# A change to a kernel

A Trainium2 kernel in raw Bass. Each change is traced through the code before it is run; then its result is given, and at the end why.

## The inputs

From the reference program:

~~~python
kernel_name = 'mk_adj_preln_d2_adj_r2_777e24'
~~~

The reference program's inputs, by name, type and shape:

~~~text
x: float32 [128, 128, 512]
adj: float32 [128, 128]
L0_gnn_W_lang: float32 [512, 512]
L0_gnn_W_grav: float32 [512, 512]
L0_gnn_W_V: float32 [512, 512]
L0_gnn_W_O: float32 [512, 512]
L0_gnn_gate_logit: float32 []
L0_gnn_log_sigma: float32 []
L1_gnn_bias: float32 [512]
~~~

## The kernel

This version passes the check below. Lines that stand in the diff are not repeated here, as marked.

~~~python
from contextlib import ExitStack
import concourse.bass as bass
from concourse import mybir
ALU = mybir.AluOpType
ACT = mybir.ActivationFunctionType
AX = mybir.AxisListType
F32 = mybir.dt.float32
F32R = mybir.dt.float32r
P = 128
GB = 4
SLOTS = 3
BANKS = 4
EPS_LN = 1e-5
EPS = 1e-8
def gnn_pair(nc, x, adj, w_lang, w_grav, w_v, w_o, gate_logit, log_sigma, bias, out):
    B, N, D = x.shape
    assert N == P and B % GB == 0 and D % P == 0 and D <= 512 and D // P == GB
    C = D // P
    NG = B // GB
    TRI = [(a, c) for a in range(C) for c in range(a + 1)]
    SUM, DIFF, SQ, DIFF4, VAR_IN, NEG_MEAN, VAR_BETWEEN, VAR, RSTD, SHIFT = range(10)
    LN_STEPS = 10
    RN_STEPS = 3
    blk = {ac: n for n, ac in enumerate(TRI)}
    G_USES = 2 * C
    SETUP = C + 2 * C + C
    PER = G_USES + GB + 2 * GB + GB
    def first_use(i):
        return GB + SETUP + PER * i
    HI_SETUP = 3 * C
    HI_PER = G_USES + 2 * GB
    def first_hi(i):
        return GB + HI_SETUP + HI_PER * i
    x_g = x.rearrange("(g b) n d -> g n b d", b=GB)
    out_g = out.rearrange("(g b) n d -> g b n d", b=GB)
    with ExitStack() as ctx:
        def sb(name, shape, dt=F32):
            return ctx.enter_context(nc.sbuf_tensor(name, shape, dt))
        def sem(name):
            return ctx.enter_context(nc.semaphore(name))
        x_ring = sb("x_ring", [P, SLOTS, GB, D])
        h = sb("h", [P, GB, D])
        hT = [sb(f"hT_{s}", [P, C, GB, P], F32R) for s in ("hi", "lo")]
        y = [sb(f"y_{s}", [P, C, GB, 2, P], F32R) for s in ("hi", "lo")]
        Lw = [sb(f"Lw_{s}", [P, 2, len(TRI), P], F32R) for s in ("hi", "lo")]
        MT = [sb(f"MT_{s}", [P, C, D], F32R) for s in ("hi", "lo")]
        v = [sb(f"v_{s}", [P, GB, D], F32R) for s in ("hi", "lo")]
        chain = sb("chain", [P, 4, GB, 2, P])
        P_sb, S, diag, A = (chain[:, n] for n in range(4))
        K = sb("K", [P, GB, P])
# ... lines 51 to 57 stand in the diff
        ident2 = sb("ident2", [P, P])
        off_diag = sb("off_diag", [P, P])
        mask = sb("mask", [P, P])
        adj2 = sb("adj2", [P, P])
        A2 = [sb(f"A2_{s}", [P, P], F32R) for s in ("hi", "lo")]
        bias_sb = sb("bias_sb", [P, D])
        scal = sb("scal", [P, 8])
        gate, lsig, w_l, w_g, egate, sig, sig2, gscale = (scal[:, n:n + 1] for n in range(8))
        w8 = sb("w8", [P, GB, 2])
        bn1 = sb("bn1", [P, GB, 6])
        bn2 = sb("bn2", [P, GB, 6])
        ln1 = sb("ln1", [P, LN_STEPS, GB])
        ln2 = sb("ln2", [P, LN_STEPS, GB])
        neg_half = sb("neg_half", [P, GB])
        quarter = sb("quarter", [P, GB])
        gscale4 = sb("gscale4", [P, GB])
        sq = sb("sq", [P, GB, 2])
        sqc = sb("sqc", [P, GB])
        rn = sb("rn", [P, GB, 2])
        wr = sb("wr", [P, GB, 2])
# ... lines 78 to 84 stand in the diff
        ring = ctx.enter_context(nc.psum_tensor("ring", [P, BANKS, 512], F32))
        p_ps = ctx.enter_context(nc.psum_tensor("p_ps", [P, GB, 2, P], F32))
        r_ps = ctx.enter_context(nc.psum_tensor("r_ps", [P, GB, 2, P], F32))
        kt_ps = r_ps[:, 0:GB // 2].rearrange("p a b m -> p (a b m)").rearrange("p (b m) -> p b m", b=GB)
# ... lines 89 to 95 stand in the diff
        drained = sem("drained")
        hi_ready = sem("hi_ready")
        setup_mm = sem("setup_mm")
        t_done, g_done, p_done, v_done = sem("t_done"), sem("g_done"), sem("p_done"), sem("v_done")
        pt_done, r_done, kt_done, kv_done, l1_done = (
            sem("pt_done"), sem("r_done"), sem("kt_done"), sem("kv_done"), sem("l1_done"))
        h_ready = sem("h_ready")
        p_copied = sem("p_copied")
        exp_done = sem("exp_done")
        tg_ready = sem("tg_ready")
        kt_hi = sem("kt_hi")
        h2_hi = sem("h2_hi")
        bn1_done, bn2_done = sem("bn1_done"), sem("bn2_done")
        s_ready = sem("s_ready")
        sq_ready = sem("sq_ready")
        u_ready = sem("u_ready")
        a_ready = sem("a_ready")
        deg_step = sem("deg_step")
        k_ready = sem("k_ready")
# ... lines 115 to 126 stand in the diff
            def load_x(g):
                sp.dma_start(x_ring[:, bass.ds(g % SLOTS, 1)].rearrange("p s b d -> p (s b) d"),
                             x_g[bass.ds(g, 1)].rearrange("g n b d -> (g n) b d")).then_inc(x_loaded, 16)
            def store_out(g, use):
                for b in range(GB):
                    sp.wait_ge(drained, use + b + 1)
                    sp.dma_start(out_g[bass.ds(g, 1), b].rearrange("g n d -> (g n) d"),
                                 x_out[:, b]).then_inc(out_stored, 16)
            def iteration(i, load=True, store=True, after=True):
                if load:
                    sp.wait_ge(x_loaded, 16 * i + 32)
                    sp.wait_ge(drained, first_use(i) + (G_USES + GB if store else 0))
# ... lines 139 to 153 stand in the diff
            store_out(NG - 1, first_use(NG))
            sp.wait_ge(out_stored, 16 * GB * NG)
        @block.gpsimd
        def _(pool):
            pool.memset(ident[:, :], 0.0).then_inc(ident_set, 1)
            pool.memset(ident2[:, :], 0.0).then_inc(ident_set, 1)
            pool.memset(off_diag[:, :], 1.0).then_inc(ident_set, 1)
            pool.memset(neg_half[:, :], -0.5).then_inc(ident_set, 1)
            pool.memset(quarter[:, :], 0.25).then_inc(ident_set, 1)
            pool.memset(rn[:, :, :], 1.0).then_inc(ident_set, 1)
            pool.wait_ge(ident_set, 6)
            for m, fill in ((ident, 1.0), (ident2, 2.0), (off_diag, 0.0)):
                pool.affine_select(out=m[:, :], in_=m[:, :], compare_op=ALU.not_equal, fill=fill,
                                   base=0, pattern=[[-1, P]], channel_multiplier=1).then_inc(ident_ready, 1)
            def std_factors(g, bn, bn_done, t, step):
                pool.wait_ge(bn_done, GB * g + GB)
                pool.tensor_tensor(t[:, SUM], bn[:, :, 1], bn[:, :, 4], ALU.add).then_inc(step, 1)
                pool.tensor_tensor(t[:, DIFF], bn[:, :, 1], bn[:, :, 4], ALU.subtract).then_inc(step, 1)
                pool.tensor_tensor(t[:, SQ], bn[:, :, 2], bn[:, :, 5], ALU.add).then_inc(step, 1)
                pool.wait_ge(step, LN_STEPS * g + 3)
                pool.tensor_tensor(t[:, DIFF4], t[:, DIFF], quarter[:, :], ALU.mult).then_inc(step, 1)
                pool.tensor_scalar(t[:, VAR_IN], t[:, SQ], 1.0 / D, EPS_LN, ALU.mult, ALU.add).then_inc(step, 1)
                pool.tensor_scalar(t[:, NEG_MEAN], t[:, SUM], -0.5, None, ALU.mult).then_inc(step, 1)
                pool.wait_ge(step, LN_STEPS * g + 4)
                pool.tensor_tensor(t[:, VAR_BETWEEN], t[:, DIFF4], t[:, DIFF], ALU.mult).then_inc(step, 1)
                pool.wait_ge(step, LN_STEPS * g + 7)
                pool.tensor_tensor(t[:, VAR], t[:, VAR_BETWEEN], t[:, VAR_IN], ALU.add).then_inc(step, 1)
                pool.wait_ge(step, LN_STEPS * g + 8)
                pool.tensor_tensor(t[:, RSTD], t[:, VAR], neg_half[:, :], ALU.pow).then_inc(step, 1)
# ... lines 183 to 213 stand in the diff
                pool.tensor_tensor(wr[:, :, :], rn[:, :, :], w8[:, :, :], ALU.mult).then_inc(rn_step, 1)
            def iteration(i, before=True, after=True):
# ... lines 216 to 237 stand in the diff
            act.dma_start(gate, gate_logit.unsqueeze(0).to_broadcast([P, 1])).then_inc(consts_loaded, 16)
            act.dma_start(lsig, log_sigma.unsqueeze(0).to_broadcast([P, 1])).then_inc(consts_loaded, 16)
            act.dma_start(adj_sb[:, :], adj).then_inc(consts_loaded, 16)
            act.dma_start(bias_sb[:, :], bias.unsqueeze(0).to_broadcast([P, D])).then_inc(consts_loaded, 16)
            def apply_norm1(g, wait_free=True):
                act.wait_ge(ln1_step, LN_STEPS * (g + 1))
                if wait_free:
                    act.wait_ge(t_done, GB * g)
                for b in range(GB):
                    xb = x_ring[:, bass.ds(g % SLOTS, 1), b].rearrange("p s d -> p (s d)")
                    act.activation(h[:, b], xb, ACT.Relu, bias=ln1[:, SHIFT, b:b + 1],
                                   scale=ln1[:, RSTD, b:b + 1]).then_inc(h_ready, 1)
            def t_hi(g, b, n):
                act.wait_ge(t_done, GB * g + b + 1)
                act.activation(hT[0][:, :, b], bank(n).rearrange("p (c m) -> p c m", c=C), ACT.Copy)\
                   .then_inc(hi_ready, 1)
            def iteration(i, before=True, after=True):
                n = 0
                if before:
                    act.wait_ge(p_done, GB * i)
                for a in range(C):
                    for l in range(2):
                        act.wait_ge(g_done, G_USES * i + n + 1)
                        act.activation(y[0][:, a, :, l], bank(n).rearrange("p (b m) -> p b m", b=GB), ACT.Copy)\
                           .then_inc(hi_ready, 1)
                        n += 1
                        if before and n == 3:
                            w_g_K_g(i - 1)
                    if before and a == C - 2:
                        kt_copy(i - 1)
                n += GB
                if after:
                    apply_norm1(i + 1)
                if before:
                    act.wait_ge(s_ready, i)
                    act.wait_ge(diag_ready, i)
                for half in range(2):
                    act.wait_ge(p_done, GB * i + 2 * half + 2)
                    act.activation(P_sb[:, 2 * half:2 * half + 2], p_ps[:, 2 * half:2 * half + 2], ACT.Copy)\
# ... lines 277 to 283 stand in the diff
                    n += 1
                    if after:
# ... lines 286 to 296 stand in the diff
                for b in range(GB):
                    e = act.activation(A[:, b, 1], A[:, b, 1], ACT.Exp, bias=gbias[:, b:b + 1], scale=gscale)
# ... lines 299 to 343 stand in the diff
                return t.bitcast(F32)
            def lo(out, ps, hi, n_hi, scale=None):
                dve.wait_ge(hi_ready, n_hi)
                if scale is None:
                    return dve.tensor_tensor(out, ps, part(hi), ALU.subtract)
                return dve.scalar_tensor_tensor(out=out, in0=ps, scalar=scale, in1=part(hi),
                                                op0=ALU.mult, op1=ALU.subtract)
            def t_lo(b, n, n_hi):
# ... lines 352 to 359 stand in the diff
            def similarities(g):
                dve.wait_ge(r_done, g + 1)
                dve.wait_ge(s_ready, g + 1)
                dve.scalar_tensor_tensor(out=A[:, :, 1], in0=S[:, :, 1], scalar=-2.0, in1=r_ps[:, :, 1],
                                         op0=ALU.mult, op1=ALU.add).then_inc(u_ready, 1)
                dve.tensor_tensor(A[:, :, 0], S[:, :, 0], r_ps[:, :, 0], ALU.mult).then_inc(a_ready, 1)
            maskb = mask[:, :].unsqueeze(1).to_broadcast([P, GB, P])
            def mask_l(g):
                dve.wait_ge(a_ready, 3 * g + 1)
                dve.scalar_tensor_tensor(out=A[:, :, 0], in0=A[:, :, 0], scalar=0.0, in1=maskb,
                                         op0=ALU.max, op1=ALU.mult).then_inc(a_ready, 1)
            def mask_g(g):
                dve.wait_ge(exp_done, g + 1)
                dve.scalar_tensor_tensor(out=A[:, :, 1], in0=A[:, :, 1], scalar=1.0, in1=maskb,
                                         op0=ALU.min, op1=ALU.mult).then_inc(a_ready, 1)
            def row_factors(g):
                dve.wait_ge(a_ready, 3 * g + 3)
                dve.tensor_reduce(deg[:, 0], A, AX.X, ALU.add).then_inc(deg_step, 1)
                dve.wait_ge(deg_step, 5 * g + 1)
                dve.tensor_tensor(deg[:, 1], deg[:, 0], rn[:, :, :], ALU.mult).then_inc(deg_step, 1)
                dve.wait_ge(deg_step, 5 * g + 2)
                dve.tensor_scalar(deg[:, 1], deg[:, 1], EPS, None, ALU.max).then_inc(deg_step, 1)
                dve.wait_ge(deg_step, 5 * g + 3)
                dve.reciprocal(deg[:, 2], deg[:, 1]).then_inc(deg_step, 1)
                dve.wait_ge(deg_step, 5 * g + 4)
                dve.tensor_tensor(deg[:, 3], deg[:, 2], wr[:, :, :], ALU.mult).then_inc(deg_step, 1)
            def combine(g):
                dve.wait_ge(tg_ready, g + 1)
                for b in range(GB):
                    e = dve.scalar_tensor_tensor(out=K[:, b], in0=A[:, b, 0], scalar=deg[:, 3, b, 0:1],
                                                 in1=K[:, b], op0=ALU.mult, op1=ALU.add)
                e.then_inc(k_ready, 1)
            def kt_lo(g):
# ... lines 393 to 400 stand in the diff
                    dve.tensor_tensor(x2[:, b], bank(n + b), xb, ALU.add).then_inc(drained, 1)
                def stats(b):
                    dve.wait_ge(drained, use + b + 1)
                    dve.bn_stats(bn2[:, b], x2[:, b]).then_inc(bn2_done, 1)
                add(0)
                for b in range(1, GB):
# ... lines 407 to 416 stand in the diff
                dve.tensor_tensor(x_out[:, b], bank(n), x_out[:, b], ALU.add).then_inc(drained, 1)
            def iteration(i, before=True, after=True):
                n = 0
                hi = first_hi(i)
                for a in range(C):
                    for l in range(2):
                        hi = hi + 1
                        lo(y[1][:, a, :, l], bank(n).rearrange("p (b m) -> p b m", b=GB), y[0][:, a, :, l], hi)\
                            .then_inc(drained, 1 if before or n < G_USES - 1 else 1 + GB)
                        n += 1
                        if before and n == 1:
                            mask_g(i - 1)
                            row_factors(i - 1)
                        if before and n == 3:
                            combine(i - 1)
                        if after and n == 5:
                            x_stats(i + 1)
                    if before and a == C - 2:
                        kt_lo(i - 1)
                if before:
                    residual(i - 1, n, first_use(i) + n)
                n += GB
                for b in range(GB):
                    hi = hi + 1
                    lo(v[1][:, b], bank(n), v[0][:, b], hi).then_inc(drained, 1)
                    n += 1
                    if after:
                        hi = hi + 1
                        t_lo(b, n, hi).then_inc(drained, 1 if before or b < GB - 1 else 1 + GB)
                        n += 1
                    if b == 0:
                        dve.wait_ge(diag_ready, i + 1)
                        if before:
                            dve.wait_ge(r_done, i)
                            dve.wait_ge(rn_step, RN_STEPS * i)
                        dve.tensor_reduce(sq[:, :, :], diag, AX.X, ALU.add).then_inc(sq_ready, 1)
                        dve.wait_ge(sq_ready, 2 * i + 1)
                        dve.tensor_scalar(sqc[:, :], sq[:, :, 0], EPS * EPS, None, ALU.max).then_inc(sq_ready, 1)
# ... lines 455 to 464 stand in the diff
                if before:
                    output(i - 1, 1, n)
                mask_l(i)
# ... lines 468 to 474 stand in the diff
            dve.tensor_tensor(adj2[:, :], adj_sb[:, :], adj_sb[:, :], ALU.mult).then_inc(weights_ready, 1)
            dve.wait_ge(exp_gate, 2)
            dve.tensor_scalar(w_l, egate, 1.0, None, ALU.add).then_inc(scalars, 1)
            dve.tensor_scalar(sig2, sig, sig, -2.0, ALU.mult, ALU.mult).then_inc(scalars, 1)
            dve.wait_ge(scalars, 2)
            dve.reciprocal(w_l, w_l).then_inc(scalars, 1)
            dve.reciprocal(gscale, sig2).then_inc(scalars, 1)
            dve.wait_ge(scalars, 4)
            dve.tensor_scalar(w_g, w_l, -1.0, 1.0, ALU.mult, ALU.add).then_inc(scalars, 1)
            dve.wait_ge(scalars, 5)
# ... lines 485 to 499 stand in the diff
                    for a in range(c, C):
                        e = lo(Lw[1][:, l, blk[a, c]], bank(use)[:, (a - c) * P:(a - c + 1) * P],
# ... lines 502 to 515 stand in the diff
            mask_g(g)
            row_factors(g)
            combine(g)
            kt_lo(g)
# ... lines 520 to 533 stand in the diff
                for c in range(C):
                    mm = pe.transpose(bank(n)[:, c * P:(c + 1) * P], h[:, b, c * P:(c + 1) * P], ident[:, :])
                mm.then_inc(t_done, 1)
            def product(out, terms):
                for k, (lhsT, rhs) in enumerate(terms):
                    mm = pe.matmul(out, lhsT, rhs, start=(k == 0), stop=(k == len(terms) - 1))
                return mm
            def y_block(a, l, n, use):
                free(use)
                product(bank(n), [t for c in range(a + 1) for t in passes(
                    [w[:, l, blk[a, c]] for w in Lw],
                    [w[:, c].rearrange("p b m -> p (b m)") for w in hT])]).then_inc(g_done, 1)
            def transposes_K(g):
                pe.wait_ge(k_ready, g + 1)
                for b in range(GB):
                    mm = pe.transpose(kt_ps[:, b], K[:, b], ident[:, :])
                mm.then_inc(kt_done, 1)
            def k_v(g, b, n, use):
                free(use)
                product(bank(n), passes([w[:, b] for w in KT], [w[:, b] for w in v])).then_inc(kv_done, 1)
            def layer1(g, b, n, use):
                pe.wait_ge(h2_split, GB * g + b + 1)
                free(use)
                product(bank(n), passes([w[:, :] for w in A2], [w[:, b] for w in h2])).then_inc(l1_done, 1)
            def iteration(i, before=True, after=True):
                n, use = 0, first_use(i)
                for a in range(C):
                    for l in range(2):
                        y_block(a, l, n, use + n)
                        n += 1
                    if before and a == C - 2:
                        transposes_K(i - 1)
                if before:
                    pe.wait_ge(kt_split, i)
                    for b in range(GB):
                        k_v(i - 1, b, n + b, use + n + b)
                n += GB
                pe.wait_ge(drained, use + G_USES)
                for b in range(GB):
                    product(p_ps[:, b].rearrange("p l m -> p (l m)"), [t for a in range(C) for t in passes(
                        [w[:, a, b] for w in hT],
                        [w[:, a, b].rearrange("p l m -> p (l m)") for w in y])]).then_inc(p_done, 1)
                for b in range(GB):
                    free(use + n)
                    product(bank(n), [t for c in range(C) for t in passes(
                        [w[:, c, b] for w in hT], [w[:, c] for w in MT])]).then_inc(v_done, 1)
                    n += 1
                    if b == 1:
                        pe.wait_ge(p_copied, 2 * i + 2)
                        for k in range(2 * GB):
                            mm = pe.transpose(p_ps[:, k // 2, k % 2], P_sb[:, k // 2, k % 2], ident[:, :])
                        mm.then_inc(pt_done, 1)
                    if after:
                        transposes_h(i + 1, b, n, use + n)
                        n += 1
                pe.wait_ge(rn_step, RN_STEPS * (i + 1))
                for k in range(2 * GB):
                    b, l = k // 2, k % 2
                    src = (rn, sq)[l][:, b, l:l + 1].to_broadcast([P, P])
                    mm = pe.transpose(r_ps[:, b, l], src, ident[:, :])
                mm.then_inc(r_done, 1)
# ... lines 595 to 628 stand in the diff
            use = first_use(g) + PER - GB
            transposes_K(g)
            pe.wait_ge(kt_split, NG)
            for b in range(GB):
                k_v(g, b, b, use + b)
            for b in range(GB):
                layer1(g, b, b, use + GB + b)
_INS = ["x", "adj", "L0_gnn_W_lang", "L0_gnn_W_grav", "L0_gnn_W_V", "L0_gnn_W_O",
        "L0_gnn_gate_logit", "L0_gnn_log_sigma", "L1_gnn_bias"]
def kernel(**inputs):
    import numpy as np
    import concourse.bacc as bacc
    from concourse.bass_utils import run_bass_kernel_spmd
    nc = bacc.Bacc("TRN2", target_bir_lowering=False, num_devices=1)
    arrays, args = {}, []
    for name in _INS:
        a = np.ascontiguousarray(inputs[name])
        if a.ndim == 0:
            a = a.reshape(1)
        arrays[f"in_{name}"] = a
        args.append(nc.dram_tensor(f"in_{name}", a.shape, mybir.dt.from_np(a.dtype), kind="ExternalInput").ap())
    out = nc.dram_tensor("out", arrays["in_x"].shape, F32, kind="ExternalOutput").ap()
    gnn_pair(nc, *args, out)
    r = run_bass_kernel_spmd(nc, [arrays], core_ids=[0])
    return r.results[0]["out"]
~~~

## The check

Each version is built for the chip and then run in the instruction-level simulator with its race detector on. The run must end, and the outputs must be finite and agree with the reference within bounds. A version can fail by a data race, a semaphore race, a deadlock, NaN or inf, wrong values, a read of memory that it has not written, or a refusal by the build. The simulator fills memory that was never written with NaN and refuses most reads of bytes that still belong to an earlier tile.

## Change 1, to the kernel above

~~~diff
--- before.py
+++ after.py
@@ -51,7 +51,7 @@
         KT = [sb(f"KT_{s}", [P, GB, P], F32R) for s in ("hi", "lo")]
         x2 = sb("x2", [P, GB, D])
         x_out = sb("x_out", [P, GB, D])
-        xh2 = sb("xh2", [P, GB, D])
+        h2f = sb("h2f", [P, GB, D])
         h2 = [sb(f"h2_{s}", [P, GB, D], F32R) for s in ("hi", "lo")]
         adj_sb = sb("adj_sb", [P, P])
         ident = sb("ident", [P, P])
@@ -78,7 +78,7 @@
         gbias = sb("gbias", [P, GB])
         deg = sb("deg", [P, 4, GB, 2])
         raw_l = x2[:, :, :]
-        raw_g = xh2[:, :, :]
+        raw_g = h2f[:, :, :]
         raw_v = x_ring[:, SLOTS - 1]
         raw_o = chain[:, 0:2].rearrange("p a b l m -> p (a b l m)").rearrange("p (c n) -> p c n", c=C)
         w_oT = chain[:, 2:4].rearrange("p a b l m -> p (a b l m)").rearrange("p (c n) -> p c n", c=C)
@@ -89,7 +89,7 @@
         def bank(use):
             return ring[:, use % BANKS]
         x_loaded, consts_loaded = sem("x_loaded"), sem("consts_loaded")
-        w_loaded = [sem(f"w_loaded_{s}") for s in ("o", "l", "g", "v")]
+        w_loaded = [sem(f"w_loaded_{s}") for s in ("lang", "grav", "o", "v")]
         out_stored = sem("out_stored")
         ident_set, ident_ready = sem("ident_set"), sem("ident_ready")
         exp_gate, scalars, weights_ready, a2_hi = sem("exp_gate"), sem("scalars"), sem("weights_ready"), sem("a2_hi")
@@ -115,12 +115,15 @@
         kt_split = sem("kt_split")
         h2_split = sem("h2_split")
         ln1_step, ln2_step = sem("ln1_step"), sem("ln2_step")
-        xh2_ready = sem("xh2_ready")
+        h2_done = sem("h2_done")
         x2b_ready = sem("x2b_ready")
         diag_ready = sem("diag_ready")
         rn_step = sem("rn_step")
         def passes(hi_lo_lhs, hi_lo_rhs):
             return [(hi_lo_lhs[0], hi_lo_rhs[0]), (hi_lo_lhs[0], hi_lo_rhs[1]), (hi_lo_lhs[1], hi_lo_rhs[0])]
+        def wait_for(eng, sem, count):
+            if not isinstance(count, int) or count > 0:
+                eng.wait_ge(sem, count)
         block = ctx.enter_context(nc.Block())
         @block.sync
         def _(sp):
@@ -139,15 +142,15 @@
                     load_x(i + 2)
                 if store:
                     store_out(i - 1, first_use(i) + PER - GB * (1 if after else 2))
+            for raw, w, loaded in ((raw_l, w_lang, w_loaded[0]), (raw_g, w_grav, w_loaded[1]),
+                                   (raw_o, w_o, w_loaded[2]), (raw_v, w_v, w_loaded[3])):
+                sp.dma_start(raw, w.rearrange("(c p) n -> p c n", p=P)).then_inc(loaded, 16)
             load_x(0)
-            sp.dma_start(raw_o, w_o.rearrange("(c p) n -> p c n", p=P)).then_inc(w_loaded[0], 16)
-            sp.dma_start(raw_l, w_lang.rearrange("(c p) n -> p c n", p=P)).then_inc(w_loaded[1], 16)
-            sp.dma_start(raw_g, w_grav.rearrange("(c p) n -> p c n", p=P)).then_inc(w_loaded[2], 16)
-            sp.dma_start(raw_v, w_v.rearrange("(c p) n -> p c n", p=P)).then_inc(w_loaded[3], 16)
             sp.wait_ge(x_loaded, 16)
             load_x(1)
             iteration(0, store=False)
-            with sp.Fori(1, NG - 2) as i:
+            iteration(1)
+            with sp.Fori(2, NG - 2) as i:
                 iteration(i)
             iteration(NG - 2, load=False)
             iteration(NG - 1, load=False, after=False)
@@ -183,31 +186,28 @@
                 pool.wait_ge(step, LN_STEPS * g + 9)
                 pool.tensor_tensor(t[:, SHIFT], t[:, NEG_MEAN], t[:, RSTD], ALU.mult).then_inc(step, 1)
             def norm1(g):
-                if not isinstance(g, int) or g:
-                    pool.wait_ge(h_ready, GB * g)
+                wait_for(pool, h_ready, GB * g)
                 std_factors(g, bn1, bn1_done, ln1, ln1_step)
             def add_bias(g, b):
+                if b == 0:
+                    wait_for(pool, out_stored, 16 * GB * g)
+                pool.wait_ge(bn2_done, GB * g + b + 1)
                 pool.tensor_tensor(x_out[:, b], x2[:, b], bias_sb[:, :], ALU.add).then_inc(x2b_ready, 1)
             def norm2(g):
                 std_factors(g, bn2, bn2_done, ln2, ln2_step)
-                pool.wait_ge(out_stored, 16 * GB * g)
-                pool.wait_ge(h2_split, GB * g)
-                pool.wait_ge(ln2_step, LN_STEPS * g + LN_STEPS)
-                add_bias(g, 0)
-                for b in range(GB):
-                    pool.tensor_scalar(xh2[:, b], x2[:, b], ln2[:, RSTD, b:b + 1], ln2[:, SHIFT, b:b + 1],
-                                       ALU.mult, ALU.add).then_inc(xh2_ready, 1)
+            def h2_lo(g, b):
+                pool.wait_ge(h2_hi, GB * g + b + 1)
+                pool.tensor_tensor(h2[1][:, b], h2f[:, b], h2[0][:, b].bitcast(F32), ALU.subtract)\
+                    .then_inc(h2_split, 1)
             def diagonal(g):
                 pool.wait_ge(p_copied, 2 * g + 2)
-                if not isinstance(g, int) or g:
-                    pool.wait_ge(sq_ready, 2 * g)
+                wait_for(pool, sq_ready, 2 * g)
                 two_i = ident2[:, :].unsqueeze(1).to_broadcast([P, 2 * GB, P])
                 pool.tensor_tensor(diag.rearrange("p b l m -> p (b l) m"),
                                    P_sb.rearrange("p b l m -> p (b l) m"), two_i, ALU.mult).then_inc(diag_ready, 1)
             def row_norms(g):
                 pool.wait_ge(sq_ready, 2 * g + 2)
-                if not isinstance(g, int) or g:
-                    pool.wait_ge(k_ready, g)
+                wait_for(pool, k_ready, g)
                 pool.tensor_tensor(rn[:, :, 0], sqc[:, :], neg_half[:, :], ALU.pow).then_inc(rn_step, 1)
                 pool.tensor_tensor(gbias[:, :], sq[:, :, 1], gscale4[:, :], ALU.mult).then_inc(rn_step, 1)
                 pool.wait_ge(rn_step, RN_STEPS * g + 2)
@@ -216,22 +216,30 @@
                 if after:
                     norm1(i + 1)
                 if before:
+                    for b in range(GB // 2):
+                        add_bias(i - 1, b)
                     norm2(i - 1)
                 diagonal(i)
+                if before:
+                    h2_lo(i - 1, 0)
                 row_norms(i)
                 if before:
                     for b in range(1, GB):
+                        h2_lo(i - 1, b)
+                    for b in range(GB // 2, GB):
                         add_bias(i - 1, b)
-            pool.wait_ge(ident_ready, 3)
             norm1(0)
             pool.wait_ge(scalars, 10)
             pool.wait_ge(consts_loaded, 16 * 4)
             iteration(0, before=False)
-            with pool.Fori(1, NG - 1) as i:
+            iteration(1)
+            with pool.Fori(2, NG - 1) as i:
                 iteration(i)
             iteration(NG - 1, after=False)
             norm2(NG - 1)
-            for b in range(1, GB):
+            for b in range(GB):
+                h2_lo(NG - 1, b)
+            for b in range(GB):
                 add_bias(NG - 1, b)
         @block.scalar
         def _(act):
@@ -277,7 +285,6 @@
                        .then_inc(p_copied, 1)
                 if before:
                     act.wait_ge(kv_done, GB * i)
-                    act.wait_ge(l1_done, GB * (i - 1))
                 for b in range(GB):
                     act.wait_ge(v_done, GB * i + b + 1)
                     act.activation(v[0][:, b], bank(n), ACT.Copy).then_inc(hi_ready, 1)
@@ -286,11 +293,20 @@
                         t_hi(i + 1, b, n)
                         n += 1
                     if before:
-                        h2_copy(i - 1, b)
+                        for q in range(2 * b, 2 * b + 2):
+                            (h2_full if q < GB else h2_copy)(i - 1, q % GB)
                 exponentials(i)
+            def h2_full(g, b):
+                if b == 0:
+                    act.wait_ge(ln2_step, LN_STEPS * (g + 1))
+                    wait_for(act, h2_split, GB * g)
+                act.activation(h2f[:, b], x2[:, b], ACT.Relu, bias=ln2[:, SHIFT, b:b + 1],
+                               scale=ln2[:, RSTD, b:b + 1]).then_inc(h2_done, 1)
             def h2_copy(g, b):
-                act.wait_ge(xh2_ready, GB * g + b + 1)
-                act.activation(h2[0][:, b], xh2[:, b], ACT.Relu).then_inc(h2_hi, 1)
+                act.wait_ge(h2_done, GB * g + b + 1)
+                if b == 0:
+                    wait_for(act, l1_done, GB * g)
+                act.activation(h2[0][:, b], h2f[:, b], ACT.Copy).then_inc(h2_hi, 1)
             def exponentials(g):
                 act.wait_ge(u_ready, g + 1)
                 act.wait_ge(rn_step, RN_STEPS * (g + 1))
@@ -299,45 +315,48 @@
                 e.then_inc(exp_done, 1)
             def w_g_K_g(g):
                 act.wait_ge(deg_step, 5 * g + 5)
-                act.wait_ge(kt_done, g)
+                wait_for(act, kt_done, g)
                 for b in range(GB):
                     e = act.activation(K[:, b], A[:, b, 1], ACT.Copy, scale=deg[:, 3, b, 1:2])
                 e.then_inc(tg_ready, 1)
             def kt_copy(g):
                 act.wait_ge(kt_done, g + 1)
-                act.wait_ge(kv_done, GB * g)
+                wait_for(act, kv_done, GB * g)
                 act.activation(KT[0][:, :, :], kt_ps, ACT.Copy).then_inc(kt_hi, 1)
-            act.wait_ge(x_loaded, 16)
-            apply_norm1(0, wait_free=False)
             act.wait_ge(consts_loaded, 16 * 4)
             act.activation(egate, gate, ACT.Exp, scale=-1.0).then_inc(exp_gate, 1)
             act.activation(sig, lsig, ACT.Exp).then_inc(exp_gate, 1)
-            for b in range(GB):
-                t_hi(0, b, b)
+            use = 0
+            for l in range(2):
+                for c in range(C):
+                    act.wait_ge(setup_mm, use + 1)
+                    for a in range(c, C):
+                        e = act.activation(Lw[0][:, l, blk[a, c]], bank(use)[:, (a - c) * P:(a - c + 1) * P],
+                                           ACT.Copy, scale=0.5 if a == c else 1.0)
+                    e.then_inc(hi_ready, 1)
+                    use += 1
             act.wait_ge(weights_ready, 1)
             act.activation(A2[0][:, :], adj2[:, :], ACT.Copy).then_inc(a2_hi, 1)
-            done = C
-            for l in range(2):
-                for c in range(C):
-                    done += 1
-                    act.wait_ge(setup_mm, done)
-                    for a in range(c, C):
-                        e = act.activation(Lw[0][:, l, blk[a, c]], bank(GB + done - 1)[:, (a - c) * P:(a - c + 1) * P],
-                                           ACT.Copy, scale=0.5 if a == c else 1.0)
-                    e.then_inc(hi_ready, 1)
+            apply_norm1(0, wait_free=False)
+            use += C
             for c in range(C):
-                done += 1
-                act.wait_ge(setup_mm, done)
-                act.activation(MT[0][:, c], bank(GB + done - 1), ACT.Copy).then_inc(hi_ready, 1)
+                act.wait_ge(setup_mm, use + 1)
+                act.activation(MT[0][:, c], bank(use), ACT.Copy).then_inc(hi_ready, 1)
+                use += 1
+            for b in range(GB):
+                t_hi(0, b, use + b)
             iteration(0, before=False)
-            with act.Fori(1, NG - 1) as i:
+            iteration(1)
+            with act.Fori(2, NG - 1) as i:
                 iteration(i)
             iteration(NG - 1, after=False)
             w_g_K_g(NG - 1)
             kt_copy(NG - 1)
-            act.wait_ge(l1_done, GB * (NG - 1))
-            for b in range(GB):
-                h2_copy(NG - 1, b)
+            for b in range(GB):
+                h2_full(NG - 1, b)
+                if b:
+                    h2_copy(NG - 1, b - 1)
+            h2_copy(NG - 1, GB - 1)
         @block.vector
         def _(dve):
             def part(t):
@@ -352,8 +371,7 @@
                 return lo(hT[1][:, :, b], bank(n).rearrange("p (c m) -> p c m", c=C), hT[0][:, :, b], n_hi)
             def x_stats(g):
                 dve.wait_ge(x_loaded, 16 * g + 16)
-                if not isinstance(g, int) or g:
-                    dve.wait_ge(ln1_step, LN_STEPS * g)
+                wait_for(dve, ln1_step, LN_STEPS * g)
                 for b in range(GB):
                     xb = x_ring[:, bass.ds(g % SLOTS, 1), b].rearrange("p s d -> p (s d)")
                     dve.bn_stats(bn1[:, b], xb).then_inc(bn1_done, 1)
@@ -393,8 +411,8 @@
                 dve.wait_ge(kt_hi, g + 1)
                 dve.tensor_tensor(KT[1][:, :, :], kt_ps, part(KT[0][:, :, :]), ALU.subtract).then_inc(kt_split, 1)
             def residual(g, n, use):
-                dve.wait_ge(xh2_ready, GB * g)
-                dve.wait_ge(x2b_ready, GB * g)
+                wait_for(dve, h2_done, GB * g)
+                wait_for(dve, x2b_ready, GB * g)
                 def add(b):
                     xb = x_ring[:, bass.ds(g % SLOTS, 1), b].rearrange("p s d -> p (s d)")
                     dve.wait_ge(kv_done, GB * g + b + 1)
@@ -407,10 +425,6 @@
                     add(b)
                     stats(b - 1)
                 stats(GB - 1)
-            def h2_lo(g, b):
-                dve.wait_ge(h2_hi, GB * g + b + 1)
-                dve.scalar_tensor_tensor(out=h2[1][:, b], in0=xh2[:, b], scalar=0.0, in1=part(h2[0][:, b]),
-                                         op0=ALU.max, op1=ALU.subtract).then_inc(h2_split, 1)
             def output(g, b, n):
                 dve.wait_ge(l1_done, GB * g + b + 1)
                 dve.wait_ge(x2b_ready, GB * g + b + 1)
@@ -455,10 +469,7 @@
                     if b == 1:
                         dve.wait_ge(pt_done, i + 1)
                         dve.tensor_tensor(S, p_ps[:, :, :, :], P_sb, ALU.add).then_inc(s_ready, 1)
-                    if before and b >= 1:
-                        h2_lo(i - 1, b - 1)
-                if before:
-                    h2_lo(i - 1, GB - 1)
+                if before:
                     output(i - 1, 0, n)
                     n += 1
                 similarities(i)
@@ -468,7 +479,6 @@
                 if before:
                     output(i - 1, 2, n + 1)
                     output(i - 1, 3, n + 2)
-            x_stats(0)
             dve.wait_ge(ident_ready, 3)
             dve.wait_ge(consts_loaded, 16 * 4)
             dve.tensor_tensor(mask[:, :], adj_sb[:, :], off_diag[:, :], ALU.mult)
@@ -485,15 +495,7 @@
             for b in range(GB):
                 dve.tensor_copy(w8[:, b], scal[:, 2:4]).then_inc(scalars, 1)
             dve.tensor_copy(gscale4[:, :], gscale.to_broadcast([P, GB])).then_inc(scalars, 1)
-            hi = 0
-            for b in range(GB):
-                hi += 1
-                t_lo(b, b, hi).then_inc(drained, 1)
-            use = GB
-            for c in range(C):
-                dve.wait_ge(setup_mm, c + 1)
-                dve.tensor_copy(w_oT[:, c], bank(use)).then_inc(drained, 1)
-                use += 1
+            use, hi = 0, 0
             for l in range(2):
                 for c in range(C):
                     hi += 1
@@ -502,14 +504,23 @@
                                Lw[0][:, l, blk[a, c]], hi, 0.5 if a == c else 1.0)
                     e.then_inc(drained, 1)
                     use += 1
+            x_stats(0)
+            for c in range(C):
+                dve.wait_ge(setup_mm, use + 1)
+                dve.tensor_copy(w_oT[:, c], bank(use)).then_inc(drained, 1)
+                use += 1
             for c in range(C):
                 hi += 1
                 lo(MT[1][:, c], bank(use), MT[0][:, c], hi).then_inc(drained, 1)
                 use += 1
             dve.wait_ge(a2_hi, 1)
             dve.tensor_tensor(A2[1][:, :], adj2[:, :], part(A2[0][:, :]), ALU.subtract).then_inc(weights_ready, 1)
+            for b in range(GB):
+                hi += 1
+                t_lo(b, use + b, hi).then_inc(drained, 1)
             iteration(0, before=False)
-            with dve.Fori(1, NG - 1) as i:
+            iteration(1)
+            with dve.Fori(2, NG - 1) as i:
                 iteration(i)
             iteration(NG - 1, after=False)
             g = NG - 1
@@ -520,14 +531,11 @@
             use = first_use(g) + PER - GB
             residual(g, 0, use)
             for b in range(GB):
-                h2_lo(g, b)
-            for b in range(GB):
                 output(g, b, b)
         @block.tensor
         def _(pe):
             def free(use):
-                if not isinstance(use, int) or use >= BANKS:
-                    pe.wait_ge(drained, use - BANKS + 1)
+                wait_for(pe, drained, use - BANKS + 1)
             def transposes_h(g, b, n, use):
                 pe.wait_ge(h_ready, GB * g + b + 1)
                 free(use)
@@ -595,34 +603,37 @@
                 if before:
                     for b in range(GB):
                         layer1(i - 1, b, n + b, use + n + b)
+            use = 0
+            for l, raw in enumerate((raw_l, raw_g)):
+                pe.wait_ge(w_loaded[l], 16)
+                for c in range(C):
+                    free(use)
+                    product(bank(use)[:, 0:D - c * P],
+                            [(raw[:, e, c * P:(c + 1) * P], raw[:, e, c * P:D]) for e in range(C)])\
+                        .then_inc(setup_mm, 1)
+                    use += 1
+            pe.wait_ge(w_loaded[2], 16)
             pe.wait_ge(ident_ready, 3)
-            for b in range(GB):
-                transposes_h(0, b, b, b)
-            use = GB
-            pe.wait_ge(w_loaded[0], 16)
             for c in range(C):
                 free(use)
                 for r in range(C):
                     mm = pe.transpose(bank(use)[:, r * P:(r + 1) * P], raw_o[:, r, c * P:(c + 1) * P], ident[:, :])
                 mm.then_inc(setup_mm, 1)
                 use += 1
-            for l, raw in enumerate((raw_l, raw_g)):
-                pe.wait_ge(w_loaded[1 + l], 16)
-                for c in range(C):
-                    free(use)
-                    product(bank(use)[:, 0:D - c * P],
-                            [(raw[:, e, c * P:(c + 1) * P], raw[:, e, c * P:D]) for e in range(C)])\
-                        .then_inc(setup_mm, 1)
-                    use += 1
             pe.wait_ge(w_loaded[3], 16)
+            pe.wait_ge(drained, use)
             for c in range(C):
                 free(use)
                 product(bank(use), [(raw_v[:, e, c * P:(c + 1) * P], w_oT[:, e]) for e in range(C)])\
                     .then_inc(setup_mm, 1)
                 use += 1
+            for b in range(GB):
+                transposes_h(0, b, use, use)
+                use += 1
             pe.wait_ge(weights_ready, 2)
             iteration(0, before=False)
-            with pe.Fori(1, NG - 1) as i:
+            iteration(1)
+            with pe.Fori(2, NG - 1) as i:
                 iteration(i)
             iteration(NG - 1, after=False)
             g = NG - 1
~~~

### Trace

**Step 1. Hunks in order.**
- `xh2` becomes `h2f`, same shape; `raw_g` aliases it. `w_loaded` is reordered to lang, grav, o, v. `xh2_ready` becomes `h2_done`. `wait_for` skips constant counts of 0 or below.
- SP: weights load before `load_x(0)`, and `iteration(1)` is peeled on every engine.
- Pool: `add_bias` waits on `out_stored` and `bn2_done`; `norm2` keeps only `std_factors`; `h2_lo` moves here from Vector; the `ident_ready` wait goes.
- Act: new `h2_full`; `h2_copy` reads `h2f`; the `l1_done` waits move into `h2_copy`; setup becomes Lw, A2, norm1(0), MT, `t_hi`.
- DVE: `residual` waits on `h2_done`; `h2_lo` goes; setup becomes Lw, `x_stats(0)`, `w_oT`, MT, A2, `t_lo`.
- PE: setup becomes Lw products, `w_o` transposes, MT products, then `transposes_h(0)`.

**Step 2. Weight semaphores and aliases.** SP pairs `raw_l` with `w_loaded[0]`, `raw_g` with 1, `raw_o` with 2 and `raw_v` with 3. PE waits on `w_loaded[l]`, `w_loaded[2]` and `w_loaded[3]`, which agrees. `raw_v` is x slot 2; `load_x(2)` waits for `drained` at first_use(0) = 4 + 16 = 20. Setup increments are Lw 8, `w_oT` 4, MT 4, `t_lo` 4, in all 20, so the MT products are over before the load.

**Step 3. Setup banks and hi counts.** Uses are Lw 0..7, `w_oT` 8..11, MT 12..15, `t` 16..19. PE, Act and DVE all carry `use` through these values. Act's `hi_ready` sequence is Lw 1..8, MT 9..12, `t_hi` 13..16. DVE's `hi` follows it, because `w_oT` does not count. first_hi(0) = 4 + 12 = 16, so the iteration starts correctly. `pe.wait_ge(drained, use)` with use 12 covers `w_oT` before MT reads it.

**Step 4. Does the new setup order block?** DVE finishes Lw, then `x_stats(0)` gives `bn1_done` 4. Pool runs norm1(0), and Act then runs `apply_norm1(0)` after A2, for which `weights_ready` 1 came earlier. PE meanwhile does `w_o` and MT, freed by DVE. Act does MT, PE transposes h, and Act and DVE split it. No cycle. Act's dropped `x_loaded` wait is replaced through `ln1_step`, `bn1_done` and DVE's `x_loaded` wait.

**Step 5. Removed Pool wait on `ident_ready`.** `ident2` is first read by `diagonal(0)`, after `p_copied` 2. Act raises that after `p_done`, and PE waited for `ident_ready` 3 before. `neg_half`, `quarter` and `rn` are covered by `ident_set` 6. Ordered.

**Step 6. What did moving `t_lo` take with it?** In the old DVE setup, `t_lo(0..3)` came first, and the A2 low part raised `weights_ready` to 2 afterwards. PE's `pe.wait_ge(weights_ready, 2)` therefore also stood behind all of hT. In the new order the instruction with `.then_inc(weights_ready, 1)` comes before the loop `t_lo(b, use + b, hi)`. The count 2 now says nothing about hT.

What else orders PE's first read of hT? `iteration(0, before=False)` begins with `y_block(0, 0, 0, 20)`. That calls `free(20)`, which is `drained >= 20 - 4 + 1 = 17`. `drained` is 16 after Lw, `w_oT` and MT, so 17 means that `t_lo` for b = 0 alone has finished.

**Step 7. Which bytes does that first product read?** Its right operand is `w[:, c].rearrange("p b m -> p (b m)") for w in hT`, so hT hi and lo at c = 0 for all four b. The writers are `act.activation(hT[0][:, :, b], ...)` and DVE's `lo(hT[1][:, :, b], ...)`, one b at a time.

At `drained` 17, hT[1] for b = 1, 2, 3 may be unwritten. hT[0] for those b is not ordered either: `hi_ready` 13 is all that `drained` 17 carries. PE's own `transposes_h(0, 1..3)` precede in queue order, but they write ring banks 1..3, not hT. Nothing makes PE wait for the copies out of those banks.

The second y product waits for 18, the third for 19 and the fourth for 20. Only the fourth is safe. The block `pe.wait_ge(drained, use + G_USES)` comes later, before `p_ps`. The last PE lines before `iteration(0)` are printed, and no further wait stands there.

**Step 8. Is a steady iteration the same?** No. There `t_lo(i+1, b)` is followed by four layer-1 uses. `free(first_use(i+1))` demands first_use(i+1) - 3, which includes one output drain past every `t_lo`. For i = 0 to 1, the last `t_lo` adds 1 + GB and is also last of its four. Only the setup entry is exposed.

**Step 9. The h2 path.** `h2_full(g, 0)` waits for `ln2_step` 10(g+1) and `h2_split` 4g, covering Pool's reads of `h2f`. `h2_copy` waits for its own `h2_done` and for `l1_done` 4g. `h2_lo` waits for `h2_hi`, which carries that `l1_done` to h2[1]. Could Pool rewrite `ln2` under Act? `std_factors(g)` needs `bn2_done` 4g+4, which DVE raises after `residual` waited for `h2_done` 4g; ordered.

**Step 10. Loop deadlock.** Pool at iteration 2 blocks in `h2_lo(1, 0)` until Act's b = 2 copy. Act reaches it with v and t drains from DVE, which in that loop need `diag_ready` 3 and `rn_step` 6, both already given. PE waits for `rn_step` 9 only after its v loop. The tail order is also free of a cycle. `add_bias(1, 0)` needs `out_stored` 64, the stores of group 0, made in SP's `iteration(1)`.

**Step 11. Operands.** `h2_lo` on Pool has SBUF operands only, with an F32R output. The Trainium skill bars Pool from PSUM; it does not say anything on F32R outputs there. NG is 128 / 4 = 32, more than SP's peel needs.

**Step 12. Weighing.** The certain fault is the first y product reading hT for b = 1..3 with only `drained` 17 behind it, while Act and DVE write those bytes. The wait that closed it lost its meaning in the reorder. A read of unwritten hT could follow from the same fault, but the unordered access should be reported first. Forecast: a data race.

Verdict before the run: it fails with a data race (chance of passing: 4 in 100).

### Result

The version failed with a data race.

~~~text
RaceCondition: Single-core race (core 0)
READ(hT_hi) without proper synchronization with prior op WRITE(hT_hi) which is Activation instruction #37, but this READ is only synchronized with Activation instructions through #36.
Prior Instruction I-528 : ACT Activation wait:S[t_done]>=2 out=[dt.float32r@hT_hi_set+128:[[2048, 128], [512, 4], [1, 128]]] in=[dt.float32@ring_set+512:[[2048, 128], [1, 512]], 0, 1, 0] func=ActivationFunctionType.Copy  update:S[hi_ready]++1
Current Instruction I-1644 :  PE Matmult wait:S[drained]>=17 out=[dt.float32@ring_set:[[2048, 128], [1, 512]]] in=[dt.float32r@hT_hi_set:[[2048, 128], [1, 512]], dt.float32r@Lw_hi_set:[[2560, 128], [1, 128]]] start_tensor_calc=True stop_tensor_calc=False tile_size=(128, 128) tile_position=(0, 0) 
~~~

## Trying a fix

Step 7 found it: Activation #37 is `t_hi(0, 1, 17)`, waiting on `t_done` 2 and writing `hT_hi` at offset 128; the matmul reads 512 columns behind `drained` 17. PE must wait for all 20 setup drains, each `t_lo` carrying its `hi_ready`.

~~~diff
--- before.py
+++ after.py
@@ -632,4 +632,5 @@
                 use += 1
             pe.wait_ge(weights_ready, 2)
+            pe.wait_ge(drained, use)
             iteration(0, before=False)
             iteration(1)
~~~

After the four transposes `use` is 20, the total of Lw 8, `w_oT` 4, MT 4 and `t_lo` 4, so both halves of hT are complete before the first y product. The `t_lo` calls need only transposes already issued, so no cycle arises, and the next increment of `drained` follows a later product. The remaining risk is a second fault hidden in the moved h2 path or the peeled loops, whose traced waits appear to hold. Chance of passing: 87 in 100.

The patched version passed the check.

The run shows that the race is gone, and the check found no second fault behind it in the moved h2 path or the peeled loops; the patched version was not run on a chip. It cures the fault. The first product reads all four slices, hi and lo, so as a whole it needs every `t_lo`; only its first matmul, which reads hT hi alone, could have been let in once the four `t_hi` copies were done. The rest of the change stands. The steady loop needs no such wait, by step 8.

## Why change 1 failed

The rule, from the code and the overview page of the Trainium skill, is that engines run independently, so a PE read needs a semaphore that covers every writer of its bytes. Before the change, `t_lo` preceded the second `weights_ready` increment on Vector, so PE's wait on that count covered hT as well. So did `free(20)`: the four `t_lo` gave counts 1 to 4 of `drained` then, and give 17 to 20 now, so its wait for 17 covers only the first of them.

A chip has the same missing wait: PE could multiply by hT bytes not yet written. Wrong numbers there are possible, not run.

The trace in hindsight. Step 7 decided it, with step 6 naming the guarantee lost from `weights_ready`. Its forecast of a data race came true.

The patched version differs from the failing one by a single wait before `iteration(0)`. Its pass supports steps 8 to 10: the steady loop, the h2 path and the deadlock check hold in the simulator. Pool's F32R output in step 11 also built and ran there. The read of unwritten hT that step 12 allowed for is not in the message, which reports the race alone.

To carry over. When setup work is reordered, list for each wait on another engine which earlier instructions it covered only by queue order. Then recount whether the ring's `free` wait covers every slice that the first consumer reads.
